# A change to a kernel

A Trainium2 kernel in raw Bass. Each change is traced through the code before it is run; then its result is given, and at the end why.

## The inputs

From the reference program:

~~~python
kernel_name = 'mk_lm_tower_d1_tok_ids2048_r4_b093f1'
~~~

The reference program's inputs, by name, type and shape:

~~~text
x: int32 [16, 128]
L0_tok_embed_table: float32 [4096, 16]
L0_tok_W1: float32 [8, 16, 512]
L0_tok_b1: float32 [8, 512]
L0_tok_W2: float32 [8, 512, 512]
L0_tok_b2: float32 [8, 512]
L0_attn_Wq: float32 [512, 512]
L0_attn_bq: float32 [512]
L0_attn_Wk: float32 [512, 128]
L0_attn_bk: float32 [128]
L0_attn_Wv: float32 [512, 128]
L0_attn_bv: float32 [128]
L0_attn_Wo: float32 [512, 512]
L0_attn_bo: float32 [512]
L0_ffn_w_gate_up: float32 [4096, 512]
L0_ffn_w_proj: float32 [512, 2048]
~~~

## The kernel

This version passes the check below. Parts that the changes do not touch are left out, as marked.

~~~python
from contextlib import ExitStack
import numpy as np
import concourse.bass as bass
from concourse import mybir
P = 128
ALU = mybir.AluOpType
ACT = mybir.ActivationFunctionType
AX = mybir.AxisListType
F32 = mybir.dt.float32
F32R = mybir.dt.float32r
BF16 = mybir.dt.bfloat16
F16 = mybir.dt.float16
U32 = mybir.dt.uint32
LN_EPS = 1e-5
# ... lines 15 to 19 left out
def wait(eng, sem, value):
    if isinstance(value, int) and value <= 0:
# ... lines 22 to 31 left out
def lm_tower(nc, x_ids, emb, W1, b1, W2, b2, Wq, bq, Wk, bk, Wv, bv, Wo, bo, w_gu, w_proj, out):
    NB, T = x_ids.shape
    V, E = emb.shape
    CB, _, D = W1.shape
    VC = V // CB
    KD = D // P
    RB = VC // P
    KV = Wk.shape[1]
    HD = 32
    NH, NG = D // HD, KV // HD
    REP = NH // NG
    H2 = w_gu.shape[0]
    HF = H2 // 2
    JF = HF // P
    TB = 4
    NBLK = NB // TB
    TW = TB * T
    assert T == P and V // CB == 512 and D == 512 and KV == P and TW == 512
    table = nc.dram_tensor("token_table", [V, D], F32, kind="Internal").ap()
# ... lines 51 to 53 left out
    rope_dram = nc.inline_tensor(rope.astype(np.float32), "rope_table").ap()
    with ExitStack() as ctx:
        sb = lambda name, shape, dt=F32: ctx.enter_context(nc.sbuf_tensor(name, shape, dt))
        ident = sb("ident", [P, P])
        identb = sb("identb", [P, P], BF16)
        w_gu_t = sb("w_gu_t", [P, KD, H2], BF16)
        w_proj_t = sb("w_proj_t", [P, JF, D], BF16)
        ids = sb("ids", [P, NB], U32)
        early = w_proj_t[:].rearrange("p j d -> p (j d)")
        mask_s = early[:, 0:REP * T].rearrange("p (r t) -> p r t", t=T)
        mask_t = early[:, REP * T:2 * REP * T].rearrange("p (r t) -> p r t", t=T)
        pick = early[:, 2 * REP * T:(2 * REP + NH) * T].rearrange("p (n t) -> p n t", t=T)
        wqkv_raw = sb("wqkv_raw", [P, KD, D + 2 * KV])
        wo_raw = sb("wo_raw", [P, REP, D])
        wqkv_in, wo_in = ctx.enter_context(nc.semaphore("wqkv_in")), ctx.enter_context(nc.semaphore("wo_in"))
        shared = dict(locals())
        for name in ("ctx", "nc", "sb"):
            del shared[name]
# ... lines 72 to 79 stand in the diff
    NQ = 2
    G = 2 * D // GROUP
    assert CB * NQ * 2 * P == H2 and E <= 32 and RB == KD == 2 * NQ
    with ExitStack() as ctx:
        sb = lambda name, shape, dt=F32: ctx.enter_context(nc.sbuf_tensor(name, shape, dt))
        sem = lambda name: ctx.enter_context(nc.semaphore(name))
        ps = lambda name, shape, dt=F32: ctx.enter_context(nc.psum_tensor(name, shape, dt))
        emb_nat = sb("emb_nat", [P, 2, RB, SPLIT])
        w1_raw = sb("w1_raw", [SPLIT, 2, D])
        emb_s = sb("emb_s", [SPLIT, 2, VC], F32R)
        w1_s = sb("w1_s", [SPLIT, 2, D], F32R)
        b1_nat = sb("b1_nat", [CB * KD, P])
        b1_t = sb("b1_t", [P, CB * KD])
# ... lines 93 to 103 left out
        q_sum = sb("q_sum", [P, G])
# ... lines 105 to 121 left out
        b1_tr, b1_ready = sem("b1_tr"), sem("b1_ready")
# ... lines 123 to 138 left out
        table_rows = table.rearrange("(c p j) d -> p c j d", p=P, j=RB)
# ... lines 140 to 145 left out
        def is_first(c):
            return isinstance(c, int) and c == 0
        def is_last(c):
            return isinstance(c, int) and c == CB - 1
        block = ctx.enter_context(nc.Block())
        @block.sync
        def _(sp):
# ... lines 153 to 182 left out
            def codebook(c, b):
                if not is_last(c):
                    load_w2(c + 1, 1 - b)
                if not (isinstance(c, int) and c + 2 >= CB):
                    load_w1(c + 2, b)
                    load_embedding(c + 2, b)
                for j in range(RB):
                    if not is_first(c):
                        store_row(c - 1, j)
                    if j % 2 == 1 and not is_last(c):
                        load_gate_up(c + 1, j // 2)
                if not is_last(c):
                    load_b2(c + 1, 1 - b)
                if isinstance(c, int) and c in next_loads:
                    next_loads[c]()
            def load_q():
                sp.dma_start(wqkv_raw[:, :, 0:D], Wq.rearrange("(k p) n -> p k n", p=P)).then_inc(wqkv_in, 16)
            def load_kv():
                for w, c0 in ((Wk, D), (Wv, D + KV)):
                    sp.dma_start(wqkv_raw[:, :, c0:c0 + KV], w.rearrange("(k p) n -> p k n", p=P)).then_inc(wqkv_in, 16)
            def load_ids():
                with nc.allow_non_contiguous_dma(reason="one transposing load of the token ids"):
                    sp.dma_start(ids[:], x_ids.rearrange("b t -> t b").bitcast(U32)).then_inc(ids_in, 16)
            def load_output():
                for g in range(NG):
                    sp.dma_start(wo_raw[HD * g:HD * (g + 1)],
                                 Wo[REP * HD * g:REP * HD * (g + 1)].rearrange("(r d) n -> d r n", d=HD)).then_inc(wo_in, 16)
# ... lines 210 to 217 left out
        def _(pool):
            nc.gpsimd.memset(emb_nat[:], 0.0).then_inc(zeroed, 1)
            nc.gpsimd.memset(w1_raw[:], 0.0).then_inc(zeroed, 1)
            nc.gpsimd.memset(ident[:], 0.0).then_inc(ident_step, 1)
            pool.wait_ge(ident_step, 1)
            nc.gpsimd.affine_select(out=ident[:], in_=ident[:], compare_op=ALU.not_equal, fill=1.0, base=0,
                                    pattern=[[-1, P]], channel_multiplier=1).then_inc(ident_step, 1)
            pool.wait_ge(ident_step, 2)
            nc.gpsimd.tensor_copy(identb[:], ident[:]).then_inc(ident_ready, 1)
            nc.gpsimd.memset(mask_s, 0.0)
            nc.gpsimd.memset(mask_t, 0.0)
            nc.gpsimd.memset(pick, 0.0).then_inc(ident_step, 1)
            pool.wait_ge(ident_step, 3)
            nc.gpsimd.affine_select(out=mask_s, in_=mask_s, compare_op=ALU.is_ge, fill=MASKED, base=0,
                                    pattern=[[0, REP], [-1, T]], channel_multiplier=1)
            nc.gpsimd.affine_select(out=mask_t, in_=mask_t, compare_op=ALU.is_ge, fill=MASKED, base=0,
                                    pattern=[[0, REP], [1, T]], channel_multiplier=-1)
            for k in range(3):
                nc.gpsimd.affine_select(out=pick, in_=pick, compare_op=ALU.not_equal, fill=1.0, base=-k * 32,
# ... lines 237 to 263 left out
        def _(act):
            def gelu(c, b, m):
# ... lines 266 to 269 left out
                bias = b1_t[:, bass.ds(c * KD + m, 1)]
                nc.scalar.activation(act_hi[:, b, m], p_hid[:, m % 2], ACT.Gelu, bias=bias).then_inc(act_hi_done, 1)
                nc.scalar.activation(act_f[:, m % 2], p_hid[:, m % 2], ACT.Gelu, bias=bias).then_inc(gelu_done, 1)
# ... lines 273 to 289 left out
            def store_gate_up(c, i):
                act.wait_ge(q_tr, c * NQ + (i + 1))
                nc.scalar.copy(w_gu_t[:, :, bass.ds(c * NQ * 2 * P + i * 2 * P, 2 * P)],
                               p_q[:, i].rearrange("p (k s) h -> p k (s h)", s=2)).then_inc(q_stored, 1)
            def codebook(c, b):
                for j in range(RB):
                    i = j // 2
                    gelu(c, b, j)
                    if j % 2 == 0:
                        ternary_abs(c, i)
                    if j >= 2 and not is_first(c):
                        store_gate_up(c - 1, j - 2)
                    if j % 2 == 0:
                        w2_high(c, b, i)
                    else:
                        ternary_sign(c, i)
                    if j == 1 and not is_last(c):
                        embedding_high(c + 1, 1 - b)
            embedding_high(0, 0)
            act.wait_ge(b1_ready, 1)
            pairs(act, CB, codebook)
            for i in range(NQ):
                store_gate_up(CB - 1, i)
        @block.vector
        def _(dve):
            dve.wait_ge(b1_tr, 1)
            nc.vector.tensor_copy(b1_t[:], p_hid[:, 0, 0:CB * KD]).then_inc(b1_ready, 1)
            def embedding_low(c, b):
                dve.wait_ge(emb_hi, c + 1)
                lo = emb_s[32:64, b]
                nc.vector.tensor_tensor(lo, p_emb[32:64], lo.bitcast(F32), ALU.subtract).then_inc(emb_done, 1)
            def w1_high(c, b):
                wait(dve, hid_done, KD * (c - 1))
# ... lines 323 to 334 left out
            def row(c, b, j):
# ... lines 336 to 340 left out
                nc.vector.tensor_tensor(rows[:, j % 2], p_row[:, j % 2], b2_bc[:, b], ALU.add).then_inc(row_done, 1)
            def ternary_sum(c, i):
                u = c * NQ + i
                dve.wait_ge(q_abs_done, u + 1)
                nc.vector.tensor_reduce(q_sum[:], groups(q_abs[:, i]), AX.X, ALU.add).then_inc(q_sum_done, 1)
            def ternary_scale(c, i):
# ... lines 347 to 349 left out
                nc.vector.tensor_scalar(q_scale[:, i], q_sum[:], 1.0 / GROUP, SCALE_MIN, ALU.mult, ALU.max).then_inc(q_scale_done, 1)
# ... lines 351 to 355 left out
            def ternary_value(c, i):
# ... lines 357 to 359 left out
                nc.vector.tensor_tensor(q_val[:], q_abs[:, i], q_diff[:, i], ALU.add).then_inc(q_val_done, 1)
# ... lines 361 to 372 left out
            def codebook(c, b):
                for j in range(RB):
# ... lines 375 to 379 left out
                    elif finishes:
# ... lines 381 to 385 left out
                    elif finishes:
                        ternary_kept(*finish)
                    if not is_last(c):
# ... lines 389 to 396 left out
                    elif finishes:
# ... lines 398 to 409 left out
        def _(pe):
            pe.wait_ge(b1_in, 16)
            pe.wait_ge(ident_ready, 1)
            nc.tensor.transpose(p_hid[:, 0, 0:CB * KD], b1_nat[:], ident[0:CB * KD, 0:CB * KD]).then_inc(b1_tr, 1)
            def transpose_embedding(c, b):
                pe.wait_ge(emb_in[b], half(c, b) * 48 + 48)
                wait(pe, emb_done, c)
                for j in range(RB):
                    last = nc.tensor.transpose(p_emb[0:SPLIT, j * P:(j + 1) * P], emb_nat[:, b, j], ident[:])
                last.then_inc(emb_t, 1)
            def row(c, b, j):
# ... lines 421 to 425 left out
                for m in range(KD):
                    for n, (x, w) in enumerate(((act_hi, w2_hi), (act_lo, w2_hi), (act_hi, w2_lo))):
                        last = nc.tensor.matmul(p_row[:, j % 2], x[:, b, m, j * P:(j + 1) * P], w[:, b, m],
                                                start=(m == 0 and n == 0), stop=(m == KD - 1 and n == 2))
                last.then_inc(row_mm, 1)
            def transpose_weights(c, i):
# ... lines 432 to 434 left out
                for n in range(8):
                    k, s = n // 2, n % 2
                    last = nc.tensor.transpose(p_q[:, i, n], q_out[:, i, s * D + k * P:s * D + (k + 1) * P], identb[:])
                last.then_inc(q_tr, 1)
            def codebook(c, b):
                for j in range(RB):
# ... lines 441 to 443 left out
                    if is_first(c):
                        pe.wait_ge(b1_ready, 1)
                    wait(pe, gelu_done, c * KD + (j - 1))
                    nc.tensor.matmul(p_hid[:, j % 2], w1_s[:, b, j * P:(j + 1) * P], emb_s[:, b],
                                     start=True, stop=True).then_inc(hid_done, 1)
                    if not is_first(c):
                        row(c - 1, 1 - b, j)
                        if j in (1, 2):
                            transpose_weights(c - 1, j - 1)
                    if j == 1 and not is_last(c):
                        transpose_embedding(c + 1, 1 - b)
            transpose_embedding(0, 0)
            pairs(pe, CB, codebook)
            for j in range(RB):
# ... lines 458 to 464 stand in the diff
    PARTS = 3
    GROUPS = (0, 1, 4, 8, 12, NB)
    OUT_SCALE = float(D) ** -0.5
    with ExitStack() as ctx:
        sb = lambda name, shape, dt=F32: ctx.enter_context(nc.sbuf_tensor(name, shape, dt))
        sem = lambda name: ctx.enter_context(nc.semaphore(name))
        ps = lambda name, shape, dt=F32: ctx.enter_context(nc.psum_tensor(name, shape, dt))
        wqkv_hi = sb("wqkv_hi", [P, KD, NQKV], F32R)
        wqkv_lo = sb("wqkv_lo", [P, KD, NQKV], F32R)
# ... lines 474 to 479 left out
        mean1 = sb("mean1", [P, NB, 2])
        std1 = sb("std1", [P, NB])
        rstd1 = sb("rstd1", [P, NB])
# ... lines 483 to 514 left out
        w_hi, w_lo, wo_lo_done = sem("w_hi"), sem("w_lo"), sem("wo_lo_done")
        st1, ag1, var_done, std_done, rstd_done = sem("st1"), sem("ag1"), sem("var_done"), sem("std_done"), sem("rstd_done")
        xn_done, xt_mm, xhi_done, xlo_done = sem("xn_done"), sem("xt_mm"), sem("xhi_done"), sem("xlo_done")
        kv_mm, kv_out, q_mm, q_out = sem("kv_mm"), sem("kv_out"), sem("q_mm"), sem("q_out")
        v1_done, vr_done, v2_done, v3_done = sem("v1_done"), sem("vr_done"), sem("v2_done"), sem("v3_done")
        cos_done, sin_done, rot_done = sem("cos_done"), sem("sin_done"), sem("rot_done")
        qkt_mm, qkt_out = sem("qkt_mm"), sem("qkt_out")
        s_mm, max_done, nm_step = sem("s_mm"), sem("max_done"), sem("nm_step")
        nmt_mm, nmt_out = sem("nmt_mm"), sem("nmt_out")
        st_mm, phi_done, pf_done, plo_done = sem("st_mm"), sem("phi_done"), sem("pf_done"), sem("plo_done")
# ... lines 525 to 530 stand in the diff
            return isinstance(n, int) and n == NB - 1
        def has_second(n):
            return not isinstance(n, int) or n + 2 < NB
        def is_first(n):
            return isinstance(n, int) and n == 0
        def heads(ap):
            return ap.rearrange("p (n d) -> p n d", d=HD)
        def angle(i):
            return rope[:, i].unsqueeze(1).to_broadcast([P, QK // HD, HD])
        block = ctx.enter_context(nc.Block())
        @block.sync
        def _(sp):
            for w, c0, c1 in ((bq, 0, D), (bk, D, D + KV), (bv, D + KV, NQKV)):
                sp.dma_start(bqkv[:, c0:c1], w.partition_broadcast(P)).then_inc(const_in, 16)
            sp.dma_start(bo_bc[:], bo.partition_broadcast(P)).then_inc(const_in, 16)
            sp.dma_start(rope[:], rope_dram).then_inc(const_in, 16)
        @block.gpsimd
        def _(pool):
            def gather(groups):
                for i in groups:
                    for n in range(GROUPS[i], GROUPS[i + 1]):
                        nc.gpsimd.indirect_dma_start(
                            out=h[:, n], out_offset=None, in_=table,
                            in_offset=bass.IndirectOffsetOnAxis(ap=ids[:, n:n + 1], axis=0)).then_inc(gathered[i], 16)
# ... lines 555 to 573 left out
            def step(n, b):
                split_p(n, 0)
                if not is_last(n):
# ... lines 577 to 581 left out
                if not is_last(n):
                    split_v_rest(n + 1, 1 - b)
                pool.wait_ge(xn_done, n + 1)
                nc.gpsimd.tensor_tensor(h[:, n], h[:, n], bo_bc[:], ALU.add).then_inc(bo_done, 1)
# ... lines 586 to 590 left out
            nc.gpsimd.tensor_tensor(wo_lo[:], wo_raw[:], wo_hi[:].bitcast(F32), ALU.subtract).then_inc(wo_lo_done, 1)
            pairs(pool, NB, step)
        @block.scalar
        def _(act):
            act.wait_ge(wqkv_in, 48)
            nc.scalar.copy(wqkv_hi[:], wqkv_raw[:]).then_inc(w_hi, 1)
            def deviations(n0, n1, done):
                act.wait_ge(var_done, done)
                nc.scalar.activation(std1[:, n0:n1], mean1[:, n0:n1, 1], ACT.Sqrt).then_inc(std_done, 1)
            deviations(0, 1, 1)
            act.wait_ge(wo_in, 16 * NG)
            nc.scalar.copy(wo_hi[:], wo_raw[:]).then_inc(w_hi, 1)
# ... lines 603 to 628 left out
            def round_output(n, half):
                act.wait_ge(o_done, n * 2 + (half + 1))
                wait(act, y_mm, n)
                nc.scalar.copy(half_of(o_hi, half), half_of(o_f, half)).then_inc(ohi_done, 1)
            def step(n, b):
                if isinstance(n, int) and n == 1:
                    deviations(4, NB, 4)
# ... lines 636 to 645 left out
                if not is_last(n):
                    store_qkt(n + 1)
                if has_second(n):
                    project_x(n + 2)
                if not is_last(n):
                    split_v1(n + 1, 1 - b)
            project_x(0)
            deviations(1, 2, 2)
            split_v1(0, 0)
            project_x(1)
# ... lines 656 to 661 stand in the diff
        def _(dve):
            dve.wait_ge(w_hi, 1)
            def weights_low(c0, c1):
                nc.vector.tensor_tensor(wqkv_lo[:, :, c0:c1], wqkv_raw[:, :, c0:c1], wqkv_hi[:, :, c0:c1].bitcast(F32),
                                        ALU.subtract).then_inc(w_lo, 1)
            def statistics(n0, n1):
                for n in range(n0, n1):
                    if n in GROUPS:
                        i = GROUPS.index(n)
                        dve.wait_ge(gathered[i], 16 * (GROUPS[i + 1] - n))
                    nc.vector.bn_stats(h_stats[:, n], h[:, n]).then_inc(st1, 1)
                for n in range(n0, n1):
                    dve.wait_ge(st1, n + 1)
                    nc.vector.bn_aggr(mean1[:, n], h_stats[:, n]).then_inc(ag1, 1)
            def add_epsilon(n0, n1):
                dve.wait_ge(ag1, n1)
                nc.vector.tensor_scalar(mean1[:, n0:n1, 1], mean1[:, n0:n1, 1], LN_EPS, None, ALU.add).then_inc(var_done, 1)
            def inverse_deviations(n0, n1, done):
                dve.wait_ge(std_done, done)
                nc.vector.reciprocal(rstd1[:, n0:n1], std1[:, n0:n1]).then_inc(rstd_done, 1)
# ... lines 682 to 694 left out
            def store_kv(n):
# ... lines 696 to 698 left out
                nc.vector.tensor_tensor(qk[:, D:], ps_x1[:, 0:2 * KV], bqkv[:, D:], ALU.add).then_inc(kv_out, 1)
            def store_q(n):
                dve.wait_ge(q_mm, n + 1)
                wait(dve, cos_done, n)
                nc.vector.tensor_tensor(qk[:, 0:D], ps_x2[:], bqkv[:, 0:D], ALU.add).then_inc(q_out, 1)
            def rotate_sin(n):
                dve.wait_ge(q_out, n + 1)
                pair = lambda ap: ap.rearrange("p (n d two) -> p n d two", d=HD // 2, two=2)
                for i in range(2):
                    sin = rope[:, 1].rearrange("p (d two) -> p d two", two=2)[:, :, i].unsqueeze(1) \
                        .to_broadcast([P, QK // HD, HD // 2])
                    last = nc.vector.tensor_tensor(pair(r_sin[:])[:, :, :, i], pair(qk[:, 0:QK])[:, :, :, 1 - i], sin, ALU.mult)
                last.then_inc(sin_done, 1)
            def rotate(n):
                dve.wait_ge(sin_done, n + 1)
                dve.wait_ge(cos_done, n + 1)
                wait(dve, qkt_mm, n)
                by_group = lambda ap: ap.rearrange("p (g r d) -> p g r d", g=NG, d=HD)
                nc.vector.tensor_tensor(rot[:, 0:D].rearrange("p (r g d) -> p g r d", g=NG, d=HD),
                                        by_group(r_cos[:, 0:D]), by_group(r_sin[:, 0:D]), ALU.add)
                nc.vector.tensor_tensor(rot[:, D:], r_cos[:, D:], r_sin[:, D:], ALU.add).then_inc(rot_done, 1)
# ... lines 720 to 734 left out
            def invert(n, half):
                dve.wait_ge(den_mm, n + 1)
                wait(dve, o_done, n * 2 + (half - 1))
                nc.vector.reciprocal(half_of(rden, half), half_of(ps_den, half)).then_inc(rden_done, 1)
# ... lines 739 to 744 left out
            def split_output(n, half):
                dve.wait_ge(ohi_done, n * 2 + (half + 1))
                wait(dve, y_mm, n)
                nc.vector.tensor_tensor(half_of(o_lo, half), half_of(o_f, half), half_of(o_hi, half).bitcast(F32),
                                        ALU.subtract).then_inc(olo_done, 1)
            def residual(n):
                dve.wait_ge(y_mm, n + 1)
                dve.wait_ge(bo_done, n + 1)
                nc.vector.tensor_tensor(h[:, n], ps_den[:].rearrange("p r t -> p (r t)"), h[:, n], ALU.add).then_inc(h_done, 1)
            def step(n, b):
                maxima(n, 0)
                maxima(n, 1)
                if not is_last(n) and not is_first(n):
                    split_x(n + 1)
                if isinstance(n, int) and n < 2:
                    statistics(4 + 8 * n, 8 + 8 * n)
                    if n == 1:
                        add_epsilon(4, NB)
# ... lines 763 to 765 left out
                maxima(n, 2)
                maxima(n, 3)
                split_max(n)
                if not is_first(n):
                    split_output(n - 1, 0)
                    invert(n - 1, 1)
                    output(n - 1, 1)
                if not is_last(n):
                    store_kv(n + 1)
                    store_q(n + 1)
# ... lines 776 to 781 stand in the diff
                if has_second(n):
                    norm(n + 2)
# ... lines 784 to 792 stand in the diff
                    inverse_deviations(4, NB, 4)
                    dve.wait_ge(rstd_done, 4)
            norm(0)
            weights_low(0, D)
            split_x(0)
            statistics(1, 2)
            add_epsilon(1, 2)
            inverse_deviations(1, 2, 2)
            dve.wait_ge(rstd_done, 2)
            norm(1)
            dve.wait_ge(const_in, 16 * 5)
            dve.wait_ge(consts, 1)
            store_kv(0)
            statistics(2, 4)
            add_epsilon(2, 4)
            store_q(0)
            inverse_deviations(2, 4, 3)
            rotate_sin(0)
            rotate(0)
# ... lines 812 to 822 stand in the diff
                nc.vector.bn_stats(h_stats[:, n], h[:, n])
        @block.tensor
        def _(pe):
            def transpose_x(n):
                pe.wait_ge(xn_done, n + 1)
                wait(pe, kv_out, n)
                for k in range(KD):
                    last = nc.tensor.transpose(ps_x1[:, k * T:(k + 1) * T], xn[:, k * P:(k + 1) * P], ident[:])
                last.then_inc(xt_mm, 1)
            def product(out, c0, c1, done, before_last=None):
                for k in range(KD):
                    if k == KD - 1 and before_last is not None:
                        before_last()
                    for i, (x, w) in enumerate(((x_hi, wqkv_hi), (x_lo, wqkv_hi), (x_hi, wqkv_lo))):
                        last = nc.tensor.matmul(out, x[:, k], w[:, k, c0:c1], start=(k == 0 and i == 0),
                                                stop=(k == KD - 1 and i == 2))
                last.then_inc(done, 1)
# ... lines 840 to 845 left out
            def transpose_qk(n):
                pe.wait_ge(rot_done, n + 1)
                for r in range(REP + 1):
                    last = nc.tensor.transpose(x2_bf[:, r], rot[:, r * P:(r + 1) * P], identb[:])
                last.then_inc(qkt_mm, 1)
            def scores(n, g):
# ... lines 852 to 858 left out
                last = nc.tensor.matmul(ps_s[:, g % 2], identb[:], mask_s, start=False, stop=True, skip_group_check=True)
                last.then_inc(s_mm, 1)
            def transpose_max(n):
                pe.wait_ge(nm_step, n * 5 + 5)
                nc.tensor.transpose(max_bf[0:PARTS * 32, 0:T], nm_s[:].rearrange("p k n -> p (k n)"), identb[:]).then_inc(nmt_mm, 1)
            def scores_t(n, g):
# ... lines 865 to 870 left out
                for r in range(REP):
                    nc.tensor.matmul(ps_st[:, g % 2, r], pick[0:PARTS * 32, g * REP + r], nm_t[:], start=False, stop=False,
                                     skip_group_check=True)
                last = nc.tensor.matmul(ps_st[:, g % 2], identb[:], mask_t, start=False, stop=True, skip_group_check=True)
                last.then_inc(st_mm, 1)
            def values(n, b):
# ... lines 877 to 880 left out
                for i, (p, parts) in enumerate(((p_hi, (0, 1, 2)), (p_lo, (0, 1)))):
                    if i == 1:
                        pe.wait_ge(plo_done, n * NG + NG)
                    for g in range(NG):
                        last = nc.tensor.matmul(ps_den[HD * g:HD * (g + 1)], ones[:], p[:, g], start=(i == 0), stop=(i == 1),
                                                skip_group_check=True)
                    if i == 1:
                        last.then_inc(den_mm, 1)
                    for k in parts:
                        for g in range(NG):
                            cols = slice(HD * g, HD * (g + 1))
                            last = nc.tensor.matmul(ps_o[cols], v_s[:, b, k, cols], p[:, g], start=(i == 0 and k == 0),
                                                    stop=(i == 1 and k == 1), skip_group_check=True)
                last.then_inc(pv_mm, 1)
            def output(n, part):
                if is_first(n):
                    pe.wait_ge(wo_lo_done, 1)
                pe.wait_ge(olo_done, n * 2 + (part + 1))
                wait(pe, rden_done, 2 * n + 2)
                for r in range(2 * part, 2 * part + 2):
                    for i, (o, w) in enumerate(((o_hi, wo_hi), (o_lo, wo_hi), (o_hi, wo_lo))):
                        last = nc.tensor.matmul(ps_den[:].rearrange("p r t -> p (r t)"), o[:, r], w[:, r],
                                                start=(r == 0 and i == 0), stop=(r == REP - 1 and i == 2))
                if part:
                    last.then_inc(y_mm, 1)
            def step(n, b):
# ... lines 907 to 912 left out
                if not is_last(n):
# ... lines 914 to 925 left out
                if not is_last(n):
                    transpose_qk(n + 1)
                if has_second(n):
                    transpose_x(n + 2)
            transpose_x(0)
            pe.wait_ge(w_lo, 1)
            project_kv(0)
            pe.wait_ge(w_lo, 2)
            project_q(0)
            transpose_x(1)
            transpose_qk(0)
            pe.wait_ge(consts, 1)
            pairs(pe, NB, step)
# ... lines 939 to 945 stand in the diff
    G = 2 * D // GROUP
    assert QF * (D // P) == JF // 2 and wqkv_raw.shape[1] * wqkv_raw.shape[2] == 6 * TW and wo_raw.shape[1] == 4
    with ExitStack() as ctx:
# ... lines 949 to 957 stand in the diff
        x2_hi = sb("x2_hi", [P, 2, KD, TW], F16)
        x2_lo = sb("x2_lo", [P, 2, KD, TW], F16)
        gate = spare[:, 0]
        hid = sb("hid", [P, JF, TW])
        sq = spare[:, 1]
        sq_sum = spare[:, 2]
        ms = sb("ms", [P, TW])
        rms = sb("rms", [P, TW])
        inv = sb("inv", [P, TW])
        hn_f = sb("hn_f", [P, 2, TW])
        hn_hi = sb("hn_hi", [P, JF, TW], F16)
        hn_lo = sb("hn_lo", [P, JF, TW], F16)
        y = wo_raw[:, 2:4]
# ... lines 971 to 973 left out
        q_sum = sb("qp_sum", [P, G])
# ... lines 975 to 980 left out
        ps_up = ps("ps_up", [P, 2, TW])
        ps_x = ps("ps_x", [P, KD, T])
        ps_q = ps_x[:].rearrange("p k t -> p (k t)").bitcast(BF16).rearrange("p (n t) -> p n t", t=P)
        ps_sum = ps("ps_sum", [P, TW])
        ps_y = ps("ps_y", [P, 2, D])
        ag2 = sem("ag2")
        eps_done, std2_done, rstd2_done, onesq_done = sem("eps_done"), sem("std2_done"), sem("rstd2_done"), sem("onesq_done")
        xn2_done, x2_mm, x2hi_done, x2lo_done = sem("xn2_done"), sem("x2_mm"), sem("x2hi_done"), sem("x2lo_done")
        gate_mm, up_mm, silu_done, hid_done, sq_done, acc_done = (
# ... lines 990 to 996 stand in the diff
        q_over_done, q_diff_done, q_val_done, q_kept, q_out_done = (
            sem("qp_keep_done"), sem("qp_diff_done"), sem("qp_val_done"), sem("qp_kept"), sem("qp_out_done"))
        q_tr, q_stored = sem("qp_tr"), sem("qp_stored")
        def groups(t):
            return t[:].rearrange("p (g w) -> p g w", w=GROUP)
        def bcast(t):
            return t[:].unsqueeze(2).to_broadcast([P, G, GROUP])
        def first_chunks(eng, step, part, before_last=None):
            for u in range(2):
                for b in range(2):
                    step(u * 2 + b, b)
                part(u)
            with eng.Fori(2, JF // 2 - 1) as j2:
                for b in range(2):
                    step(j2 * 2 + b, b)
                part(j2)
            if before_last is not None:
# ... lines 1014 to 1016 left out
        def transpose_bank(m, t):
            if m <= 1 and t in (1, 2):
                return ps_y[:, t - 1].rearrange("p (k t) -> p k t", t=T)
            return ps_sum[:].rearrange("p (k t) -> p k t", t=T) if m <= 1 or t == TB - 1 else ps_x[:]
        def chunks(eng, m, step, after=None):
# ... lines 1022 to 1029 left out
        def last_banks(m):
            if m == NBLK - 2:
                return [ps_gate[:, 0], ps_gate[:, 1], ps_up[:, 0], ps_up[:, 1]]
            return [ps_y[:, 0], ps_y[:, 1], ps_x[:].rearrange("p k t -> p (k t)"), ps_sum[:]]
        block = ctx.enter_context(nc.Block())
        @block.sync
        def _(sp):
            sp.dma_start(q_raw[:], w_proj[0:P, 0:2 * D]).then_inc(q_in, 16)
            with sp.Fori(1, JF // 2) as u:
                sp.wait_ge(q_sign_done, u)
                sp.dma_start(q_raw[:], w_proj[bass.ds(u // QF * P, P), bass.ds(u % QF * (2 * D), 2 * D)]).then_inc(q_in, 16)
            for n in range(NB):
                sp.wait_ge(y_done, n + 1)
                sp.dma_start(out[n], y[:, n % 2]).then_inc(y_out[n % 2], 16)
            for s in y_out:
                sp.wait_ge(s, 16 * NB // 2)
        @block.gpsimd
        def _(pool):
            nc.gpsimd.memset(onesq[:], 1.0).then_inc(onesq_done, 1)
            for m in range(NBLK):
# ... lines 1050 to 1052 left out
                nc.gpsimd.tensor_tensor(acc, sq[:, 0], sq[:, 1], ALU.add).then_inc(acc_done, 2)
                def add(j, b):
                    pool.wait_ge(sq_done, m * JF + j + 1)
                    pool.wait_ge(acc_done, m * JF + j)
                    nc.gpsimd.tensor_tensor(acc, acc, sq[:, b], ALU.add).then_inc(acc_done, 1)
# ... lines 1058 to 1064 left out
                if m == 0:
                    quantise(0)
                    for b in range(2):
                        add(2 + b, b)
                    quantise(1)
                with pool.Fori(2 if m == 0 else 1, JF // 2) as j2:
                    for b in range(2):
                        add(j2 * 2 + b, b)
                    if m == 0:
                        quantise(j2)
# ... lines 1075 to 1081 stand in the diff
                wait(act, up_mm, (m - 1) * JF)
                nc.scalar.copy(x2_hi[:, m % 2, :, t * T:(t + 1) * T], transpose_bank(m, t)).then_inc(x2hi_done, 1)
            def store_proj(u):
                act.wait_ge(q_tr, u + 1)
                a, f = u // QF, u % QF
                nc.scalar.copy(w_proj_t[:, bass.ds(f * QT, QT), bass.ds(a * P, P)], ps_q).then_inc(q_stored, 1)
            def round_hn(m, j, b):
                u = m * JF + j
                act.wait_ge(hn_done, u + 1)
                if m < NBLK - 1:
                    wait(act, y_mm, m * TB)
                else:
                    act.wait_ge(part_mm, j + 1)
                nc.scalar.copy(hn_hi[:, j], hn_f[:, b]).then_inc(hnhi_done, 1)
            for t in range(TB):
                round_x(0, t)
            for m in range(NBLK):
# ... lines 1099 to 1108 left out
                def quantise(u):
# ... lines 1110 to 1115 left out
                    if not (isinstance(u, int) and (u < 2 or u == JF // 2 - 1)):
# ... lines 1117 to 1121 left out
                if m + 1 < NBLK:
                    for t in range(TB):
                        round_x(m + 1, t)
                if m == 0:
                    store_proj(JF // 2 - 3)
                act.wait_ge(ms_done, m + 1)
                nc.scalar.activation(rms[:], ms[:], ACT.Sqrt).then_inc(rms_done, 1)
                if m == 0:
                    quantise(JF // 2 - 1)
            with act.Fori(0, JF // 2) as j2:
                for b in range(2):
# ... lines 1133 to 1149 stand in the diff
                dve.wait_ge(x2hi_done, n + 1)
                wait(dve, up_mm, (m - 1) * JF)
                nc.vector.tensor_tensor(x2_lo[:, m % 2, :, t * T:(t + 1) * T], transpose_bank(m, t),
                                        x2_hi[:, m % 2, :, t * T:(t + 1) * T], ALU.subtract).then_inc(x2lo_done, 1)
            def scale(m, j, b):
                u = m * JF + j
                wait(dve, hnlo_done, u - 1)
                nc.vector.tensor_tensor(hn_f[:, b], hid[:, j], inv[:], ALU.mult).then_inc(hn_done, 1)
            def split_hn(m, j, b):
                u = m * JF + j
                dve.wait_ge(hnhi_done, u + 1)
                nc.vector.tensor_tensor(hn_lo[:, j], hn_f[:, b], hn_hi[:, j], ALU.subtract).then_inc(hnlo_done, 1)
            def residual(m, t):
# ... lines 1163 to 1170 stand in the diff
            norm(0, 0)
            for t in range(TB):
# ... lines 1173 to 1178 stand in the diff
                    if m > 0:
                        scale(m - 1, j, b)
                    dve.wait_ge(up_mm, u + 1)
                    dve.wait_ge(silu_done, u + 1)
                    if m > 0:
                        dve.wait_ge(hn_done, u - JF + 1)
                    nc.vector.tensor_tensor(hid[:, j], ps_up[:, b], gate[:, b], ALU.mult).then_inc(hid_done, 1)
                    if m > 0:
                        split_hn(m - 1, j, b)
                def quantise(u):
                    dve.wait_ge(q_abs_done, u + 1)
                    nc.vector.tensor_reduce(q_sum[:], groups(q_abs), AX.X, ALU.add).then_inc(q_sum_done, 1)
                    dve.wait_ge(q_sum_done, u + 1)
                    wait(dve, q_diff_done, u)
                    nc.vector.tensor_scalar(q_scale[:], q_sum[:], 1.0 / GROUP, SCALE_MIN, ALU.mult, ALU.max).then_inc(q_scale_done, 1)
# ... lines 1194 to 1196 left out
                def ternary(u):
                    dve.wait_ge(q_diff_done, u + 1)
                    nc.vector.tensor_tensor(q_diff[:], q_abs[:], q_diff[:], ALU.add).then_inc(q_val_done, 1)
# ... lines 1200 to 1207 left out
                if m == 0:
                    def finish_last(u):
                        if not (isinstance(u, int) and u == 0):
# ... lines 1211 to 1221 left out
                for t in range(TB):
                    if m + 1 < NBLK:
# ... lines 1224 to 1226 left out
                        if ahead < TB:
                            norm(m + 1, ahead)
                        split_x(m + 1, t)
                    if 0 < m < NBLK - 1:
                        residual(m - 1, t)
                dve.wait_ge(sum_mm, m + 1)
                nc.vector.tensor_scalar(ms[:], ps_sum[:], 1.0 / HF, RMS_EPS, ALU.mult, ALU.add).then_inc(ms_done, 1)
                dve.wait_ge(rms_done, m + 1)
                wait(dve, hn_done, m * JF)
                nc.vector.reciprocal(inv[:], rms[:]).then_inc(inv_done, 1)
# ... lines 1237 to 1239 left out
            with dve.Fori(0, JF // 2) as j2:
                for b in range(2):
                    scale(NBLK - 1, j2 * 2 + b, b)
                for b in range(2):
                    split_hn(NBLK - 1, j2 * 2 + b, b)
            for m in (NBLK - 2, NBLK - 1):
                for t in range(TB):
                    residual(m, t)
        @block.tensor
        def _(pe):
            def transpose_x(m, t):
                n = m * TB + t
                pe.wait_ge(xn2_done, n + 1)
                if (m > 1 and t < TB - 1) or (m <= 1 and t not in (1, 2)):
                    wait(pe, x2lo_done, n - 2 if m <= 1 and t == 3 else n)
                if m > 1 and t == TB - 1:
                    pe.wait_ge(ms_done, m - 1)
                for k in range(KD):
                    last = nc.tensor.transpose(transpose_bank(m, t)[:, k], xn2[:, n % 2, k * P:(k + 1) * P], ident[:])
                last.then_inc(x2_mm, 1)
            def project(m, t):
                n = m * TB + t
                if t == 0:
                    pe.wait_ge(hnlo_done, (m + 1) * JF - 1)
                wait(pe, y_done, n - 1)
                for j in range(JF):
                    if t == 0 and j == JF - 1:
                        pe.wait_ge(hnlo_done, (m + 1) * JF)
                    for x in (hn_hi, hn_lo):
                        last = nc.tensor.matmul(ps_y[:, n % 2], x[:, j, t * T:(t + 1) * T], w_proj_t[:, j],
# ... lines 1270 to 1282 stand in the diff
                if after_first is not None:
                    after_first()
# ... lines 1285 to 1292 stand in the diff
                pe.wait_ge(x2lo_done, (m + 1) * TB)
                def chunk(j, b):
                    u = m * JF + j
                    wait(pe, silu_done, u - 1)
                    for bank, col, free, done in ((ps_gate, j * P, None, gate_mm), (ps_up, HF + j * P, hid_done, up_mm)):
                        if free is not None:
                            wait(pe, free, u - 1)
                        for k in range(KD):
                            for x in (x2_hi, x2_lo):
                                last = nc.tensor.matmul(bank[:, b], w_gu_t[:, k, bass.ds(col, P)], x[:, m % 2, k],
                                                        start=(k == 0 and x is x2_hi), stop=(k == KD - 1 and x is x2_lo))
                        last.then_inc(done, 1)
                def transpose_proj(u):
                    pe.wait_ge(q_out_done, u + 1)
                    wait(pe, q_stored, u)
                    for n in range(QT):
                        last = nc.tensor.transpose(ps_q[:, n], q_out[:, n * P:(n + 1) * P], identb[:])
                    last.then_inc(q_tr, 1)
                if m == 0:
                    def transpose_before_last(u):
                        if not (isinstance(u, int) and u < 2):
# ... lines 1314 to 1318 left out
                def sum_squares():
# ... lines 1320 to 1323 left out
                    if m < NBLK - 1:
                        pe.wait_ge(x2lo_done, (m + 2) * TB)
                    nc.tensor.matmul(ps_sum[:], onesq[:], sq_sum[:, m % 2], start=True, stop=True).then_inc(sum_mm, 1)
                if m == NBLK - 1:
                    pe.wait_ge(silu_done, NBLK * JF)
                    pe.wait_ge(hid_done, NBLK * JF)
                    project_parts(m - 1, sum_squares)
                else:
                    for t in range(TB):
                        if m == 1 and t == 0:
                            pe.wait_ge(q_stored, JF // 2)
                        if m > 0 and t < TB - 1:
                            project(m - 1, t)
                        transpose_x(m + 1, t)
                        if m > 0 and t == TB - 1:
                            project(m - 1, t)
                    sum_squares()
            pe.wait_ge(y_done, (NBLK - 2) * TB)
            pe.wait_ge(ms_done, NBLK)
            project_parts(NBLK - 1)
# ... lines 1344 to 1364 left out
~~~

## The check

Each version is built for the chip and then run in the instruction-level simulator with its race detector on. The run must end, and the outputs must be finite and agree with the reference within bounds. A version can fail by a data race, a semaphore race, a deadlock, NaN or inf, wrong values, a read of memory that it has not written, or a refusal by the build. The simulator fills memory that was never written with NaN and refuses most reads of bytes that still belong to an earlier tile.

## Change 1, to the kernel above

~~~diff
--- before.py
+++ after.py
@@ -72,8 +72,12 @@
         token_table_phase(nc, **shared)
         h = sb("h", [P, NB, D])
         h_stats = sb("h_stats", [P, NB, 6])
-        attention_phase(nc, h=h, h_stats=h_stats, **shared)
-        feed_forward_phase(nc, h=h, h_stats=h_stats, **shared)
+        h_mean = sb("h_mean", [P, NB, 2])
+        h_std = sb("h_std", [P, NB])
+        h_rstd = sb("h_rstd", [P, NB])
+        kept = dict(h=h, h_stats=h_stats, h_mean=h_mean, h_std=h_std, h_rstd=h_rstd)
+        attention_phase(nc, **kept, **shared)
+        feed_forward_phase(nc, **kept, **shared)
 def token_table_phase(nc, x_ids, ids, emb, W1, b1, W2, b2, w_gu, Wq, Wk, Wv, Wo, table, ident, identb, w_gu_t,
                       wqkv_raw, wo_raw, wqkv_in, wo_in, mask_s, mask_t, pick, T, NH, V, E, CB, D, VC, KD, RB, H2, KV, HD, NG, REP, **_):
     SPLIT = 96
@@ -458,7 +462,7 @@
                 row(CB - 1, (CB - 1) % 2, j)
                 if j % 2 == 0:
                     transpose_weights(CB - 1, j // 2)
-def attention_phase(nc, table, ids, wqkv_raw, wo_raw, wqkv_in, wo_in, bq, bk, bv, bo, rope_dram, ident, identb, mask_s, mask_t, pick, h, h_stats,
+def attention_phase(nc, table, ids, wqkv_raw, wo_raw, wqkv_in, wo_in, bq, bk, bv, bo, rope_dram, ident, identb, mask_s, mask_t, pick, h, h_stats, h_mean, h_std, h_rstd,
                     NB, T, D, KD, KV, HD, NH, NG, REP, **_):
     NQKV = D + 2 * KV
     QK = D + KV
@@ -525,6 +529,7 @@
         den_mm = sem("den_mm")
         pv_mm, rden_done, o_done, ohi_done, olo_done = sem("pv_mm"), sem("rden_done"), sem("o_done"), sem("ohi_done"), sem("olo_done")
         y_mm, bo_done, h_done = sem("y_mm"), sem("bo_done"), sem("h_done")
+        h_st, h_agg, h_std_done = sem("h_st"), sem("h_agg"), sem("h_std_done")
         def half_of(t, half):
             return t[:, half * REP // 2:(half + 1) * REP // 2]
         def is_last(n):
@@ -656,6 +661,8 @@
             deviations(2, 4, 3)
             store_qkt(0)
             pairs(act, NB, step)
+            act.wait_ge(h_agg, NB - 1)
+            nc.scalar.activation(h_std[:, 0:NB - 2], h_mean[:, 0:NB - 2, 1], ACT.Sqrt).then_inc(h_std_done, 1)
             for half in range(2):
                 round_output(NB - 1, half)
         @block.vector
@@ -776,6 +783,8 @@
                     rotate_sin(n + 1)
                 if not is_first(n):
                     split_output(n - 1, 1)
+                if not is_last(n):
+                    rotate(n + 1)
                 second = not isinstance(n, int) or n > 1
                 if second:
                     dve.wait_ge(h_done, n - 1)
@@ -784,9 +793,7 @@
                 if is_first(n):
                     statistics(8, 12)
                 if second:
-                    nc.vector.bn_stats(h_stats[:, n - 2], h[:, n - 2])
-                if not is_last(n):
-                    rotate(n + 1)
+                    nc.vector.bn_stats(h_stats[:, n - 2], h[:, n - 2]).then_inc(h_st, 1)
                 if not is_first(n):
                     residual(n - 1)
                 if isinstance(n, int) and n == 1:
@@ -812,11 +819,18 @@
             split_x(1)
             dve.wait_ge(rstd_done, 3)
             pairs(dve, NB, step)
+            dve.wait_ge(h_st, NB - 2)
+            for n in range(NB - 2):
+                nc.vector.bn_aggr(h_mean[:, n], h_stats[:, n]).then_inc(h_agg, 1)
+            dve.wait_ge(h_agg, NB - 2)
+            nc.vector.tensor_scalar(h_mean[:, 0:NB - 2, 1], h_mean[:, 0:NB - 2, 1], LN_EPS, None, ALU.add).then_inc(h_agg, 1)
             for half in range(2):
                 invert(NB - 1, half)
                 output(NB - 1, half)
             for half in range(2):
                 split_output(NB - 1, half)
+            dve.wait_ge(h_std_done, 1)
+            nc.vector.reciprocal(h_rstd[:, 0:NB - 2], h_std[:, 0:NB - 2])
             residual(NB - 1)
             dve.wait_ge(h_done, NB)
             for n in (NB - 2, NB - 1):
@@ -939,7 +953,7 @@
             values(NB - 1, (NB - 1) % 2)
             output(NB - 1, 0)
             output(NB - 1, 1)
-def feed_forward_phase(nc, h, h_stats, w_gu_t, w_proj_t, w_proj, ident, identb, wqkv_raw, wo_raw, out,
+def feed_forward_phase(nc, h, h_stats, h_mean, h_std, h_rstd, w_gu_t, w_proj_t, w_proj, ident, identb, wqkv_raw, wo_raw, out,
                        NB, T, D, KD, HF, JF, TB, NBLK, TW, **_):
     QT = 2 * D // P
     QF = HF // (2 * D)
@@ -949,9 +963,6 @@
         sb = lambda name, shape, dt=F32: ctx.enter_context(nc.sbuf_tensor(name, shape, dt))
         sem = lambda name: ctx.enter_context(nc.semaphore(name))
         ps = lambda name, shape, dt=F32: ctx.enter_context(nc.psum_tensor(name, shape, dt))
-        stats2 = sb("stats2", [P, NB, 2])
-        std2 = sb("std2", [P, NB])
-        rstd2 = sb("rstd2", [P, NB])
         onesq = sb("onesq", [P, P])
         spare = wqkv_raw[:].rearrange("p k n -> p (k n)").rearrange("p (i b t) -> p i b t", i=3, t=TW)
         xn2 = wo_raw[:, 0:2]
@@ -990,7 +1001,7 @@
             sem("gate_mm"), sem("up_mm"), sem("silu_done"), sem("hid_done2"), sem("sq_done"), sem("acc_done"))
         sum_mm, ms_done, rms_done, inv_done = sem("sum_mm"), sem("ms_done"), sem("rms_done"), sem("inv_done")
         hn_done, hnhi_done, hnlo_done = sem("hn_done"), sem("hnhi_done"), sem("hnlo_done")
-        y_mm, y_done, part_mm = sem("y_mm2"), sem("y_done"), sem("part_mm")
+        y_mm, y_done, part_mm, last_mm = sem("y_mm2"), sem("y_done"), sem("part_mm"), sem("last_mm")
         y_out = [sem(f"y_out{i}") for i in range(2)]
         q_in, q_abs_done, q_sign_done, q_sum_done, q_scale_done, q_edge_done = (
             sem("qp_in"), sem("qp_abs_done"), sem("qp_sign_done"), sem("qp_sum_done"), sem("qp_scale_done"), sem("qp_edge_done"))
@@ -1075,7 +1086,7 @@
         @block.scalar
         def _(act):
             act.wait_ge(eps_done, 1)
-            nc.scalar.activation(std2[:], stats2[:, :, 1], ACT.Sqrt).then_inc(std2_done, 1)
+            nc.scalar.activation(h_std[:, NB - 2:], h_mean[:, NB - 2:, 1], ACT.Sqrt).then_inc(std2_done, 1)
             def round_x(m, t):
                 u = m * TB + t
                 act.wait_ge(x2_mm, u + 1)
@@ -1133,17 +1144,14 @@
                     round_hn(NBLK - 1, j2 * 2 + b, b)
         @block.vector
         def _(dve):
-            for n in range(NB):
-                nc.vector.bn_aggr(stats2[:, n], h_stats[:, n]).then_inc(ag2, 1)
-            dve.wait_ge(ag2, NB)
-            nc.vector.tensor_scalar(stats2[:, :, 1], stats2[:, :, 1], LN_EPS, None, ALU.add).then_inc(eps_done, 1)
-            dve.wait_ge(std2_done, 1)
-            nc.vector.reciprocal(rstd2[:], std2[:]).then_inc(rstd2_done, 1)
-            dve.wait_ge(rstd2_done, 1)
+            for n in range(NB - 2, NB):
+                nc.vector.bn_aggr(h_mean[:, n], h_stats[:, n]).then_inc(ag2, 1)
+            dve.wait_ge(ag2, 2)
+            nc.vector.tensor_scalar(h_mean[:, NB - 2:, 1], h_mean[:, NB - 2:, 1], LN_EPS, None, ALU.add).then_inc(eps_done, 1)
             def norm(m, t):
                 n = m * TB + t
                 wait(dve, x2_mm, n - 1)
-                nc.vector.tensor_scalar(xn2[:, n % 2], h[:, n], stats2[:, n, 0:1], rstd2[:, n:n + 1],
+                nc.vector.tensor_scalar(xn2[:, n % 2], h[:, n], h_mean[:, n, 0:1], h_rstd[:, n:n + 1],
                                         ALU.subtract, ALU.mult).then_inc(xn2_done, 1)
             def split_x(m, t):
                 n = m * TB + t
@@ -1163,8 +1171,10 @@
                 n = m * TB + t
                 if m < NBLK - 2:
                     dve.wait_ge(y_mm, n + 1)
+                elif m == NBLK - 2:
+                    dve.wait_ge(part_mm, JF)
                 else:
-                    dve.wait_ge(part_mm, (m - NBLK + 3) * JF)
+                    dve.wait_ge(last_mm, t + 1)
                 wait(dve, y_out[n % 2], 16 * (n // 2))
                 bank = last_banks(m)[t] if m >= NBLK - 2 else ps_y[:, n % 2]
                 nc.vector.tensor_tensor(y[:, n % 2], bank, h[:, n], ALU.add).then_inc(y_done, 1)
@@ -1173,6 +1183,9 @@
                 if t + 1 < TB:
                     norm(0, t + 1)
                 split_x(0, t)
+            dve.wait_ge(std2_done, 1)
+            nc.vector.reciprocal(h_rstd[:, NB - 2:], h_std[:, NB - 2:]).then_inc(rstd2_done, 1)
+            dve.wait_ge(rstd2_done, 1)
             for m in range(NBLK):
                 def chunk(j, b):
                     u = m * JF + j
@@ -1270,13 +1283,16 @@
                                                 start=(j == 0 and x is hn_hi), stop=(j == JF - 1 and x is hn_lo))
                 last.then_inc(y_mm, 1)
             def project_parts(m, after_first=None):
+                def term(j, t):
+                    for x in (hn_hi, hn_lo):
+                        last = nc.tensor.matmul(last_banks(m)[t], x[:, j, t * T:(t + 1) * T], w_proj_t[:, j],
+                                                start=(isinstance(j, int) and j == 0 and x is hn_hi),
+                                                stop=(isinstance(j, int) and j == JF - 1 and x is hn_lo))
+                    return last
                 def part(j):
                     pe.wait_ge(hnlo_done, m * JF + j + 1)
                     for t in range(TB):
-                        for x in (hn_hi, hn_lo):
-                            last = nc.tensor.matmul(last_banks(m)[t], x[:, j, t * T:(t + 1) * T], w_proj_t[:, j],
-                                                    start=(isinstance(j, int) and j == 0 and x is hn_hi),
-                                                    stop=(isinstance(j, int) and j == JF - 1 and x is hn_lo))
+                        last = term(j, t)
                     return last
                 for j in range(2):
                     part(j).then_inc(part_mm, 1)
@@ -1285,8 +1301,15 @@
                 with pe.Fori(1, JF // 2 - 1) as j2:
                     for b in range(2):
                         part(j2 * 2 + b).then_inc(part_mm, 1)
-                for j in range(JF - 2, JF):
-                    part(j).then_inc(part_mm, 1)
+                if m == NBLK - 2:
+                    for j in range(JF - 2, JF):
+                        part(j).then_inc(part_mm, 1)
+                else:
+                    pe.wait_ge(hnlo_done, NBLK * JF)
+                    for t in range(TB):
+                        for j in range(JF - 2, JF):
+                            last = term(j, t)
+                        last.then_inc(last_mm, 1)
             for t in range(TB):
                 transpose_x(0, t)
             for m in range(NBLK):
~~~

### Trace

1. Hunks in order.
- Top level: adds `h_mean` [P,16,2], `h_std` and `h_rstd` [P,16], passed through `kept`.
- Attention: new semaphores `h_st`, `h_agg`, `h_std_done`. ScalarE takes the square root of slots 0..13 before `round_output(NB - 1, …)`.
- Attention VectorE: `rotate(n + 1)` moves ahead of the `h_done` wait and `norm(n + 2)`. The second `bn_stats` now increments `h_st`. The tail gains `bn_aggr`, epsilon and reciprocal for slots 0..13.
- Feed-forward: `stats2`, `std2`, `rstd2` go; only slots 14 and 15 are finished there, with the reciprocal after the first block's norms.
- Feed-forward tail: `last_mm` is new. The last block's chunks 14 and 15 run per `t`, and `residual` waits on `last_mm`.

2. Names and space. `shared = dict(locals())` is taken before `h`, and the `kept` keys are not among the names printed before it, so the two keyword dictionaries do not clash. NB is 16 (2048 ids over T = 128, consistent with GROUPS ending 12, NB). The new tensors cost 128 + 64 + 64 = 256 bytes per partition; the feed-forward phase drops exactly 256, so its total is level. Attention grows by 256 bytes; its full list is left out, so no total can be formed.

3. Who counts `h_st`? It increments only when `second` holds, for n = 2..15, writing `h_stats` slots 0..13: 14 increments. `dve.wait_ge(h_st, NB - 2)` asks for 14. Before each, `dve.wait_ge(h_done, n - 1)` covers `residual(n - 2)`: at n = 2, h_done 1 is slot 0; at n = 9, 8 is slot 7; at n = 15, 14 is slot 13. The last two slots are still written by the unchanged tail `for n in (NB - 2, NB - 1)` after `h_done` NB. Every slot has its writer.

4. The aggregate chain. Fourteen `bn_aggr` bring `h_agg` to 14; the wait for 14 precedes the in-place epsilon, which brings it to 15. ScalarE waits for `NB - 1` = 15, then writes `h_std` slots 0..13. VectorE is the only engine that increments `h_agg`, so neither threshold can be met by other increments. VectorE waits `h_std_done` 1 before the reciprocal. The Trainium skill warns that the VectorE drain alone does not make a same-engine read after write safe; each such pair here has a semaphore wait between.

5. Can the new ScalarE wait lock up the tail? ScalarE stops before `round_output(NB - 1, 0)` until `h_agg` 15. VectorE raises that straight after its `pairs`, before `invert`, `output` and `split_output` of item 15. What VectorE needs of ScalarE in step 15, such as `ohi_done` for item 14, has to come from ScalarE's own `pairs`, since only item 15 is left after it. Then `round_output` waits `o_done`, raised by `output(NB - 1, …)`; `split_output` waits `ohi_done`; and the `h_std_done` wait comes after, with its activation already ahead of `round_output`. No cycle.

6. Moved `rotate(n + 1)`. Its waits are `sin_done`, `cos_done` n + 2, and `qkt_mm` n + 1. Suspicion: does the unseen cosine product depend on `norm(n + 2)`, now behind it? `norm(n + 2)` raises `xn_done` to n + 3. TensorE consumes that only in `transpose_x(n + 2)`, which sits after `transpose_qk(n + 1)`, which itself waits `rot_done` n + 2. So anything downstream of `transpose_x(n + 2)` was already behind `rotate(n + 1)`, and the cosine cannot have needed it in a version that finished. The pool's printed wait is `xn_done` n + 1 in step n, raised two norms earlier. At n = 0: rotate(1) needs q_out 2 from `store_q(1)`, issued above it in step 0, and `qkt_mm` 1 from the prologue's `transpose_qk(0)`. At n = 14, rotate(15) runs and norm does not; at n = 15 neither does. The order agrees with TensorE's.

7. Does the move disturb memory? `rotate` writes `rot`, guarded by `qkt_mm`, and reads `r_cos` and `r_sin`, guarded by the two waits. The instructions it passed, `norm`, `statistics` and `bn_stats`, touch `h`, `h_stats`, `mean1`, `rstd1` and the normalised tile. None is shared with `rot`.

8. The attention reciprocal of `h_rstd` carries no increment, and feed-forward reads it in `norm(0, 0)`. Behind it on VectorE come `residual(NB - 1)` with `h_done` and the wait for `h_done` NB. The Trainium skill describes an instruction's start as held by the preceding pipeline flush, but a same-engine read wants a wait or an explicit drain: here there is the wait for `h_done` NB, raised by the residual behind the reciprocal, then the end of one Block and a wait on `ag2` before the first `norm`. The read is well separated.

9. Feed-forward start. `bn_aggr` for slots 14 and 15 raises `ag2` to 2, waited; epsilon raises `eps_done`; ScalarE takes the root before its first `round_x`. VectorE runs norm and split_x for n = 0..3, all within slots 0..13, and waits `x2hi_done` from `round_x`, which lies behind only an already enabled root. Then `std2_done` 1, the reciprocal, and the wait for `rstd2_done`. Slots 14 and 15 are first read by norm of block 3, issued later in the m loop. The removed early waits protected only the rstd read; `xn2` lies in `wo_raw`, last used in the earlier Block.

10. `project_parts(2)`: chunks 0, 1, 2..13, 14, 15 each increment `part_mm`, total 16. `residual` for m = 2 waits JF = 16; `round_hn` for m = 3 waits j + 1, from 1 to 16. Unchanged counts.

11. `project_parts(3)`: 14 further increments take `part_mm` to 30. The old wait for 32 has gone, replaced by `last_mm` t + 1. TensorE waits `hnlo_done` NBLK*JF = 64, which VectorE reaches after all `split_hn(3, …)`, before any late residual, so there is no cycle. For t = 0 it issues j = 14 then 15, four matmuls into `ps_y[:, 0]`, start false, stop on j = 15 with `hn_lo`; then `last_mm` 1. For t = 3 the bank is `ps_sum`, `last_mm` 4. Each t still sums 16 chunks times two parts.

12. Bank conflict? `residual(3, 0)` reads `ps_y[:, 0]` after `last_mm` 1 while TensorE writes `ps_y[:, 1]`, `ps_x` or `ps_sum`. Each [P, 512] fp32 view is one 2 KiB bank, and the Trainium skill makes collisions a matter of bank and quadrant, so different banks are clean. It also states that matmuls complete in program order, so the increment on the last matmul covers its group. Residuals for m = 2 read the gate and up banks, no longer written.

13. Operands: strided 14- and 2-element fp32 views, `[P, 1]` scalars, all SBUF at partition 0, legal for VectorE and ScalarE. The riskiest new access is `residual` reading a bank while TensorE finishes the others; `dve.wait_ge(last_mm, t + 1)` with the increment after j = 15 closes it. The forecast is a pass; the unseen cosine lines and attention space are the remaining doubt.

Verdict before the run: it passes the check (chance of passing: 90 in 100).

### Result

The version passed the check.

## Why change 1 passed

A near version failed with a data race:

~~~text
RaceCondition: Single-core race (core 0)
READ(h_stats) without proper synchronization with prior op WRITE(h_stats) which is DVE instruction #601, but this READ is only synchronized with DVE instructions through #600.
Prior Instruction I-3056 : DVE BNStats wait:S[h_done]>=14 out=[dt.float32@h_stats_set+78:[[96, 128], [1, 6]]] in=[dt.float32@h_set+6656:[[8192, 128], [1, 512]]] 
Current Instruction I-3073 : DVE BNStatsAggregate out=[dt.float32@h_mean_set+26:[[32, 128], [1, 2]]] in=[dt.float32@h_stats_set+78:[[96, 128], [1, 6]]]  update:S[h_agg]++1
~~~

From that version to this one (the hunks that bear on the fault; 5 others are left out):

~~~diff
--- before.py
+++ after.py
@@ -531,5 +530,5 @@
         pv_mm, rden_done, o_done, ohi_done, olo_done = sem("pv_mm"), sem("rden_done"), sem("o_done"), sem("ohi_done"), sem("olo_done")
         y_mm, bo_done, h_done = sem("y_mm"), sem("bo_done"), sem("h_done")
-        h_agg, h_std_done = sem("h_agg"), sem("h_std_done")
+        h_st, h_agg, h_std_done = sem("h_st"), sem("h_agg"), sem("h_std_done")
         def half_of(t, half):
             return t[:, half * REP // 2:(half + 1) * REP // 2]
@@ -795,5 +794,5 @@
                     statistics(8, 12)
                 if second:
-                    nc.vector.bn_stats(h_stats[:, n - 2], h[:, n - 2])
+                    nc.vector.bn_stats(h_stats[:, n - 2], h[:, n - 2]).then_inc(h_st, 1)
                 if not is_first(n):
                     residual(n - 1)
@@ -821,4 +820,5 @@
             dve.wait_ge(rstd_done, 3)
             pairs(dve, NB, step)
+            dve.wait_ge(h_st, NB - 2)
             for n in range(NB - 2):
                 nc.vector.bn_aggr(h_mean[:, n], h_stats[:, n]).then_inc(h_agg, 1)
~~~

The place that could break most easily is the new attention tail, where VectorE reads statistics it has just written. The near version shows it. Its `bn_stats` for slot 13 (`h_stats_set+78`, 13 × 6) was DVE instruction #601 and raised no semaphore. The `bn_aggr` of that slot (`h_mean_set+26`) was synchronized only through #600, so the message names this pair as a race.

In this version `.then_inc(h_st, 1)` runs for n = 2 to 15, 14 increments, and `dve.wait_ge(h_st, NB - 2)` asks for 14. The wait passes only when all 14 slots are written.

The deciding rule is the checker's, seen in the message: queue order alone does not synchronize a same-engine read after write. The Trainium skill agrees that the drain is no fence, but says one intervening DVE op removed the measured staleness. Here `residual(NB - 2)` and 13 aggregates intervene, so harm to a chip from the near version is unclear and not run.

In the original kernel the aggregates ran in the next Block, after the attention Block had ended. The epsilon and square root are ordered by `h_agg` 14 and 15, and the reciprocal by `h_std_done`.

The trace in hindsight. Step 3 decided it: 14 increments of `h_st` meet a wait for 14, and step 4 adds that the drain alone is not enough. Step 6 rested on left-out cosine lines and on unseen Pool waits; step 5 rested partly on ScalarE lines not printed. Steps 10 and 11 took JF as 16; in symbols `part_mm` ends at 2·JF − 2 and `hnlo_done` at NBLK·JF, and the ordering holds. Step 13 named the `last_mm` read as riskiest, while the near run failed at `h_stats`. The pass settles the open doubts over the cosine order and attention space in the simulator.

To carry over. When a consumer moves from a later Block into the tail of the producer's own Block on the same engine, check that the last producer, or a later compute instruction of that engine, raises a semaphore the consumer waits on, or that an explicit drain stands between, and count the increments against the threshold.
